# A change to a kernel

A Trainium2 kernel in raw Bass. Each change is traced through the code before it is run; then its result is given, and at the end why.

## The inputs

From the reference program:

~~~python
kernel_name = 'mk_early_fusion_embed_d1_tok_img768_r4_d04811'
~~~

The reference program's inputs, by name, type and shape:

~~~text
x: float32 [32, 3, 224, 224]
x_txt: int32 [32, 128]
itok_BS_0_4095: int32 [32, 128]
L0_tok_ln1_g: float32 [768]
L0_tok_ln1_b: float32 [768]
L0_tok_W_proj: float32 [768, 192]
L0_tok_b_proj: float32 [192]
L0_tok_ln2_g: float32 [192]
L0_tok_ln2_b: float32 [192]
L0_tok_pos_embedding: float32 [1, 197, 192]
L0_tok_cls_token: float32 [1, 1, 192]
L0_txt_token_has_int: float32 [50257]
L0_txt_token_signed_norm: float32 [50257]
L0_txt_token_log_norm: float32 [50257]
L0_txt_token_is_zero: float32 [50257]
L0_txt_token_is_one: float32 [50257]
L0_txt_token_is_pow2: float32 [50257]
L0_txt_var_family_onehot: float32 [1024, 64]
L0_txt_var_family_id: int32 [1024]
L0_txt_var_outer_norm: float32 [1024]
L0_txt_var_inner_norm: float32 [1024]
L0_txt_var_has_outer: float32 [1024]
L0_txt_var_has_inner: float32 [1024]
L0_txt_var_group_id: int32 [1024]
L0_txt_ln_g: float32 [85]
L0_txt_ln_b: float32 [85]
L0_txt_W1: float32 [85, 64]
L0_txt_b1: float32 [64]
L0_txt_W2: float32 [64, 192]
L0_txt_b2: float32 [192]
L0_txt_scale: float32 []
L0_attn_gamma: float32 [192]
L0_attn_W_in: float32 [384, 192]
L0_attn_b_in: float32 [384]
L0_attn_conv_w: float32 [384, 4]
L0_attn_A: float32 [384, 16]
L0_attn_Bp: float32 [384, 16]
L0_attn_C: float32 [384, 16]
L0_attn_W_out: float32 [192, 384]
L0_attn_b_out: float32 [192]
L0_ffn_Ws: float32 [192, 8]
L0_ffn_bs: float32 [8]
L0_ffn_W1: float32 [8, 192, 768]
L0_ffn_b1: float32 [8, 768]
L0_ffn_W2: float32 [8, 768, 192]
L0_ffn_b2: float32 [8, 192]
~~~

## The kernel

This version passes the check below. Parts that the changes do not touch are left out, as marked.

~~~python
from contextlib import ExitStack
import concourse.bass as bass
from concourse import mybir
F32 = mybir.dt.float32
I32 = mybir.dt.int32
ALU = mybir.AluOpType
ACT = mybir.ActivationFunctionType
AX = mybir.AxisListType
B = 32
D = 192
HD = D // 2
IMG, PATCH, CH = 224, 16, 3
GRID = IMG // PATCH
NIMG = GRID * GRID
TXT = 128
L = 1 + NIMG + TXT
NCHUNK, Q = 4, 82
LP = NCHUNK * Q
# ... lines 19 to 34 left out
NVAR = 1024
NF = 64
# ... lines 37 to 40 left out
XROWS = NEX * CAP + SPARE * 128
ROW = D + 4
FAR = 1 << 20
EPS = 1e-5
HR = D + 6
NB = 4
KT = 128
KR = D - KT
WE = FF + FF // 2
GB = 8
# ... lines 51 to 56 stand in the diff
    n = 1
    for s in shape[1:]:
        n *= s
    v = t[0:shape[0], 0:n]
    if len(shape) == 3:
        v = v.rearrange("p (a b) -> p a b", a=shape[1])
    return v
def embed_images(nc, io, dr, keep):
    with ExitStack() as ctx:
        def sb(name, shape, dt=F32):
            return ctx.enter_context(nc.sbuf_tensor(name, shape, dt))
        def sem(name):
            return ctx.enter_context(nc.semaphore(name))
        R = GP_ROWS
# ... lines 71 to 79 stand in the diff
        g2 = sb("g2", [R, D])
        b2 = sb("b2", [R, D])
        pos = sb("pos", [R, GRID, D])
        NY = 3
        yg = [sb(f"yg{j}", [R, GRID, HR]) for j in range(NY)]
        st = sb("st1", [R, GRID, 2, 6])
        mx = [sb(f"mx1{j}", [R, GRID]) for j in range(2)]
        ve = [sb(f"ve1{j}", [R, GRID]) for j in range(2)]
        dev = sb("dev1", [R, GRID, 4])
        d2 = sb("d21", [R, GRID])
        m2 = sb("m21", [R, GRID])
        rs = [sb(f"rs1{j}", [R, GRID]) for j in range(2)]
        nb = [sb(f"nb1{j}", [R, GRID]) for j in range(2)]
        sty = sb("sty", [R, GRID, 6])
        muy = sb("muy", [R, GRID])
        dfy = sb("dfy", [R, GRID])
        vey = sb("vey", [R, GRID])
        rsy = sb("rsy", [R, GRID])
# ... lines 98 to 107 stand in the diff
        x_std = sem("x_std")
        x_sqrt = sem("x_sqrt")
        x_rstd = sem("x_rstd")
        x_normed = sem("x_normed")
# ... lines 112 to 121 left out
        tick = keep["tick"]
        y_out = [sem("y_out_first"), sem("y_out_rest")]
        assert NGRP == NY + 1
        pos_in = sem("pos_in")
# ... lines 126 to 168 stand in the diff
        @block.gpsimd
        def _(pool):
            pool.memset(keep["ident"][:], 0.0).then_inc(const, 1)
            pool.memset(keep["before"][:], 1.0).then_inc(const, 1)
# ... lines 173 to 175 left out
            pool.affine_select(out=keep["ident"][:], in_=keep["ident"][:], compare_op=ALU.not_equal, fill=1.0,
                               base=0, pattern=[[-1, 128]], channel_multiplier=1).then_inc(const, 1)
            pool.affine_select(out=keep["before"][:], in_=keep["before"][:], compare_op=ALU.is_gt, fill=0.0,
                               base=0, pattern=[[1, 128]], channel_multiplier=-1).then_inc(const, 1)
# ... lines 180 to 191 stand in the diff
                                        ).then_inc(gath, 16)
# ... lines 193 to 217 stand in the diff
            def root(g):
                act.wait_ge(x_std, g + 1)
                act.activation(rs[g % 2][:], ve[g % 2][:], ACT.Sqrt).then_inc(x_sqrt, 1)
            def normalise(g, w, j):
                act.activation(xc[j][:], xg[g % 2][:, :, bass.ds(w * PATCH, PATCH)], ACT.Identity,
# ... lines 223 to 233 left out
            def steps(g, lo, hi):
                with act.Fori(lo, hi) as p:
                    for j in range(2):
                        take(g * GRID + 2 * p + j, j)
                        normalise(g, 2 * p + 2 + j, j)
            root(0)
# ... lines 240 to 250 stand in the diff
                    root_y(g - 1)
                steps(g, EARLY, GRID // 2 - 1)
                for j in range(2):
                    take(g * GRID + GRID - 2 + j, j)
# ... lines 255 to 265 left out
        def _(pe):
            def turn(i, j):
# ... lines 268 to 270 left out
                for k in range(KC):
                    t = pe.transpose(ps_t[j][k // 3][:, k % 3, :], flat[:, k * 128:(k + 1) * 128],
                                     keep["ident"][0:R, 0:R])
                t.then_inc(turned, 1)
            def project(i, j):
                pe.wait_ge(turned_out, i + 3)
                pe.wait_ge(y_taken, i + 1)
                for k in range(KC):
                    m = pe.matmul(ps_y[j][:], xt[j][:, k, :], wg[:, k, :], start=(k == 0), stop=(k == KC - 1))
                m.then_inc(projected, 1)
# ... lines 281 to 290 stand in the diff
                for j in range(2):
                    turn(2 * p + 1 + j, 1 - j)
                    project(2 * p + j, j)
            turn(n - 1, 1)
# ... lines 295 to 297 left out
        def _(dve):
# ... lines 299 to 303 left out
            def x_arrived(g, n):
                loads = sum(((n == 0) if i < 2 else CH) * GB for i in range(g % 2, g + 1, 2))
                dve.wait_ge(x_in[g % 2][n], 16 * loads)
            def x_stats(g, w):
                half = CH * PATCH // 2
                for k in range(2):
                    dve.bn_stats(st[:, bass.ds(w, 1), k, :].rearrange("r a b -> r (a b)"),
                                 xg[g % 2][:, k * half:(k + 1) * half, bass.ds(w * PATCH, PATCH)])
            def x_moments(g):
# ... lines 313 to 319 left out
                link(dve.tensor_tensor(dev[:], q[:, :, :, 1], mx[g % 2][:, :].unsqueeze(2).to_broadcast([R, GRID, 4]),
# ... lines 321 to 343 left out
            def y_col(g, w):
                return yg[g % NY][:, bass.ds(w, 1), 0:D].rearrange("r a d -> r (a d)")
# ... lines 346 to 358 left out
            def scale_add(g, w, n):
                for a in range(n):
                    dve.wait_ge(y_mid, g * GRID + w + a + 1)
                    r = y_col(g, w + a)
                    dve.scalar_tensor_tensor(out=r, in0=r, scalar=rsy[:, bass.ds(w + a, 1)], in1=col(pos, w + a),
                                             op0=ALU.mult, op1=ALU.add).then_inc(y_scaled, 1)
            def scale_stats(g, w, n):
                dve.wait_ge(y_scaled, g * GRID + w + n)
                hold(dve, tick)
                for a in range(n):
                    dve.bn_stats(yg[g % NY][:, bass.ds(w + a, 1), D:HR].rearrange("r a d -> r (a d)"),
                                 y_col(g, w + a)).then_inc(row_done, 1)
            def steps(g, lo, hi, more=False, scale=0, w0=0):
                with dve.Fori(lo, hi) as p:
                    w = scale * p + (w0 - scale * lo)
                    for j in range(2):
                        y_take(g, 2 * p + j, j)
                        if more:
                            x_stats(g + 1, 2 * p + GRID - 2 * LATE + j)
                        if scale:
                            (scale_mul, scale_add)[j](g - 1, w, scale)
# ... lines 380 to 395 stand in the diff
            link(dve.tensor_tensor(bias1[:], bias1[:], ps_b[:], ALU.add))
            for g in range(NGRP):
                more = g + 1 < NGRP
                if g >= NY:
                    dve.wait_ge(y_out[g - NY], 16 * GB)
# ... lines 401 to 403 left out
                for n in range(2):
# ... lines 405 to 407 left out
                    steps(g, n, n + 1, more, 2 if g and n >= EARLY else 0, 2 * (n - EARLY))
# ... lines 409 to 411 left out
                    if not g:
                        dve.wait_ge(pos_in, 16 * (GB + 2))
                        part = pos[:, n * GRID // 2:(n + 1) * GRID // 2, :]
                        link(dve.tensor_tensor(part, part, b2[:, :].unsqueeze(1).to_broadcast([R, GRID // 2, D]), ALU.add))
                if more and g:
                    x_arrived(g + 1, 1)
                if not g:
                    link(dve.tensor_tensor(cls_row[:, 0:D], cls[:, 0, :], cls[:, 1, :], ALU.add))
                    link(dve.bn_stats(cls_row[:, D:HR], cls_row[:, 0:D]))
                    dve.sem_inc(cls_ok, 1)
                steps(g, 2, LATE, more, 2 if g else 0, 2 * (2 - EARLY))
# ... lines 423 to 425 left out
                steps(g, LATE, GRID // 2, False, 3 if g else 0, 2 * (LATE - EARLY))
# ... lines 427 to 434 left out
def embed_text(nc, io, dr, keep):
    with ExitStack() as ctx:
        def sb(name, shape, dt=F32):
            return ctx.enter_context(nc.sbuf_tensor(name, shape, dt))
        def sem(name):
            return ctx.enter_context(nc.semaphore(name))
        tk = keep["tk"][:, :].rearrange("p (b f) -> p b f", f=6)
        vr = keep["vr"][:, :].rearrange("p (b f) -> p b f", f=70)
        vri = keep["vr"][:, :].bitcast(I32).rearrange("p (b f) -> p b f", f=70)
# ... lines 444 to 448 left out
        mo = sb("mo", [128, B, 4 * NF + 2])
        sel = sb("sel", [128, B, 2, NF])
        pk = sb("pk", [128, HB, 4 * NF])
        ps4 = sb("ps4", [128, B, 4])
        pc = sb("pc", [128, B, 2])
        io64 = sb("io64", [128, NF])
# ... lines 455 to 468 left out
        ht = [sb(f"htt{j}", [NF + 1, 4, 128]) for j in range(2)]
        ot = [sb(f"ott{j}", [128, 4, HR]) for j in range(4)]
        w1 = sb("w1t", [FEAT, NF])
        w2 = sb("w2t", [NF + 1, D])
        sc = sb("sct", [NF + 1, 1])
        lg = sb("lgt", [FEAT, 1])
        lb = sb("lbt", [FEAT, 1])
        bb = sb("bbt", [NF, 1])
# ... lines 477 to 479 left out
        pp = [bank(nc, ctx, f"pp{j}", [128, 512]) for j in range(2)]
        pt = [bank(nc, ctx, f"pt{j}", [FEAT, 4, 128]) for j in range(2)]
        po = [bank(nc, ctx, f"po{j}", [128, 2, 256]) for j in range(2)]
        ph = [bank(nc, ctx, f"ph{j}", [128, 512]) for j in range(2)]
        w_in = sem("tw_in")
# ... lines 485 to 506 left out
        tables = MixerTables(nc, io, dr, keep, sb, sem)
        block = ctx.enter_context(nc.Block())
        T = "L0_txt_"
        wi, wo = keep["wi"], keep["wo"]
        @block.sync
        def _(sp):
            tables.load(sp)
            sp.dma_start(w1[:], io[T + "W1"]).then_inc(w_in, 16)
            sp.dma_start(w2[0:NF, :], io[T + "W2"]).then_inc(w_in, 16)
            sp.dma_start(w2[NF:NF + 1, :], io[T + "b2"].unsqueeze(0)).then_inc(w_in, 16)
            sp.dma_start(sc[:], io[T + "scale"].partition_broadcast(NF + 1)).then_inc(w_in, 16)
            with nc.allow_non_contiguous_dma(reason="one value per partition"):
                sp.dma_start(lg[:], io[T + "ln_g"].unsqueeze(1)).then_inc(w_in, 16)
                sp.dma_start(lb[:], io[T + "ln_b"].unsqueeze(1)).then_inc(w_in, 16)
                sp.dma_start(bb[:], io[T + "b1"].unsqueeze(1)).then_inc(w_in, 16)
                sp.dma_start(gam[:], io["L0_attn_gamma"].rearrange("(k p) -> p k", p=HD)).then_inc(p_in, 16)
            sp.dma_start(win_row[:, :, :], io["L0_attn_W_in"].rearrange("(k p) d -> p k d", p=128)).then_inc(p_in, 16)
            sp.dma_start(wi[HD:HD + 1, 1, :], io["L0_attn_b_in"].unsqueeze(0)).then_inc(p_in, 16)
# ... lines 525 to 527 left out
            hv = dr["h0"].rearrange("(b t) d -> t b d", t=LP)
            for n in range(NG4):
# ... lines 530 to 532 left out
                sp.dma_start(hv[1 + NIMG:L, 4 * n:4 * n + 4, :], ot[n % 4][:]).then_inc(stored[n % 2], 16)
# ... lines 534 to 536 left out
        def _(pool):
            pool.iota(io64[:], pattern=[[1, NF]], base=0, channel_multiplier=0,
# ... lines 539 to 542 left out
            for j in range(2):
                pool.memset(ht[j][NF:NF + 1, :, :], 1.0).then_inc(iot, 1)
# ... lines 545 to 548 left out
        def _(dve):
# ... lines 550 to 560 left out
            ts(tf[:, :], keep["tid"][:, :], 2.5, None, ALU.is_gt)
# ... lines 562 to 564 left out
            def inputs(u):
                s = slice(u * HB, (u + 1) * HB)
                def bc(ap):
                    return ap.unsqueeze(2).to_broadcast([128, HB, NF])
                cols = io64[:, :].unsqueeze(1).to_broadcast([128, HB, NF])
                tt(sel[:, s, 0, :], vri[:, s, 68:69].to_broadcast([128, HB, NF]), cols, ALU.is_equal)
                link(tt(sel[:, s, 1, :], bc(ff[:, s, 1]), cols, ALU.is_equal))
                tt(mo[:, s, 0:NF], vr[:, s, 0:NF], bc(va[:, s]), ALU.mult)
                link(tt(sel[:, s, 1, :], sel[:, s, 1, :], bc(va2[:, s]), ALU.mult))
                tt(mo[:, s, NF:2 * NF], vr[:, s, 0:NF], bc(tlv[:, s]), ALU.mult)
                tt(mo[:, s, 2 * NF:3 * NF], sel[:, s, 1, :], bc(va[:, s]), ALU.mult)
                tt(mo[:, s, 3 * NF:4 * NF], sel[:, s, 1, :], bc(tlv[:, s]), ALU.mult)
                dve.tensor_copy(mo[:, s, 4 * NF], va[:, s])
                dve.tensor_copy(mo[:, s, 4 * NF + 1], tlv[:, s]).then_inc(mo_ready, 1)
            def sums(u):
                for b in range(u * HB, (u + 1) * HB):
                    dve.wait_ge(summed, b + 2)
                    p = pp[b % 2]
                    tt(pk[:, b % HB, :].rearrange("p (g c f) -> p g c f", g=2, c=2),
                       p[:, 0:4 * NF].rearrange("p (g c f) -> p g c f", g=2, c=2),
                       sel[:, b, :, :].unsqueeze(2).to_broadcast([128, 2, 2, NF]), ALU.mult)
                    dve.tensor_copy(pc[:, b, :], p[:, 4 * NF:4 * NF + 2]).then_inc(sum_taken, 1)
# ... lines 587 to 636 left out
            dve.wait_ge(w_in, 16 * 7)
# ... lines 638 to 647 left out
        def _(act):
            for u in range(NU):
                s = slice(u * HB, (u + 1) * HB)
                act.activation(ft[:, s, 5:5 + NF + 4], vr[:, s, 0:NF + 4], ACT.Copy).then_inc(ft_copied, 1)
# ... lines 652 to 668 left out
            act.wait_ge(w_in, 16 * 7)
# ... lines 670 to 698 left out
        def _(pe):
            ident = keep["ident"]
# ... lines 701 to 729 left out
            pe.wait_ge(w_in, 16 * 7)
# ... lines 731 to 758 left out
class MixerTables:
    def __init__(self, nc, io, dr, keep, sb, sem):
        self.nc, self.io, self.dr, self.keep = nc, io, dr, keep
# ... lines 762 to 780 left out
        io = self.io
# ... lines 782 to 785 left out
    def store(self, sp):
        dr, keep, out = self.dr, self.keep, self.out
        sp.wait_ge(self.done_k, 1)
        sp.dma_start(dr["kd"].rearrange("(k p) n -> p k n", p=EB), self.kr[:]).then_inc(out, 16)
        sp.dma_start(dr["lamd"].rearrange("(k p n) -> p k n", p=EB, n=NS), self.lam[:]).then_inc(out, 16)
        sp.dma_start(dr["c2d"].rearrange("(k p n) -> p k n", p=EB, n=NS), self.c2[:]).then_inc(out, 16)
        sp.wait_ge(out, 48)
        with self.nc.allow_non_contiguous_dma(reason="one value per partition"):
            sp.dma_start(keep["lamc"][:], dr["lamd"].rearrange("(g p) -> p g", p=128)).then_inc(out, 16)
            sp.dma_start(keep["c2c"][:], dr["c2d"].rearrange("(g p) -> p g", p=128)).then_inc(out, 16)
        sp.wait_ge(out, 80)
    def constants(self, pool):
        keep, iot, mex = self.keep, self.consts, self.mex
# ... lines 799 to 827 left out
    def work(self, pool):
# ... lines 829 to 841 left out
        tt(ex[:].rearrange("p k n q -> p (k n) q"),
           self.lam[:].rearrange("p k n -> p (k n)").unsqueeze(2).to_broadcast([EB, NBLK * NS, Q]),
           self.mex[:, :].unsqueeze(1).to_broadcast([EB, NBLK * NS, Q]), ALU.mult).then_inc(self.argument, 1)
# ... lines 845 to 872 left out
def hold(eng, tick):
    eng.sem_inc(tick, 1)
def normalise_in(nc, io, dr, keep, xn):
    with ExitStack() as ctx:
        def sb(name, shape, dt=F32):
            return ctx.enter_context(nc.sbuf_tensor(name, shape, dt))
        def sem(name):
            return ctx.enter_context(nc.semaphore(name))
# ... lines 881 to 904 left out
        def tokens(n):
            lo, hi = PARTS4[n]
# ... lines 907 to 915 left out
        def _(sp):
            hv = dr["h0"].rearrange("(p t) d -> p t d", t=Q)
            for n in range(len(PARTS4)):
                lo, hi = tokens(n)
                sp.dma_start(h[:, lo:hi, :], hv[:, lo:hi, :]).then_inc(h_in[n], 16)
# ... lines 921 to 927 left out
        def _(dve):
# ... lines 929 to 934 left out
            def moments(n):
                lo, hi = tokens(n)
# ... lines 937 to 945 left out
                ts(vv[:, 0, lo:hi], vv[:, 1, lo:hi], EPS, None, ALU.add).then_inc(var_ok, 1)
            def scales(n):
                lo, hi = tokens(n)
# ... lines 949 to 1052 left out
def mix(nc, io, dr, keep, xn):
    with ExitStack() as ctx:
        def sb(name, shape, dt=F32):
            return ctx.enter_context(nc.sbuf_tensor(name, shape, dt))
        def sem(name):
            return ctx.enter_context(nc.semaphore(name))
# ... lines 1059 to 1098 left out
        def _(sp):
# ... lines 1100 to 1110 left out
            def body(k, last):
                for g in range(3, NG):
                    load(k, g, start(k) + 2 * (g - 2))
                if not last:
                    for g in range(3):
                        load(k + 1, g, start(k) + 2 * (NG - 2 + g))
                for m, (kind, n) in enumerate(unit_order(last)):
                    if kind == "T":
                        t0 = sum(TU[:n])
                        sp.wait_ge(free[m % 2], start(k) // 2 + m // 2 + 3)
                        hold(sp, tick_s)
                        sp.dma_start(dr["yd"][bass.ds(k * EB, EB), t0 * CB:(t0 + TU[n]) * CB],
                                     yt[n % NYT][:, 0:TU[n], :].rearrange("e t c -> e (t c)")
                                     ).then_inc(stored[n % NYT], 16)
# ... lines 1125 to 1132 left out
        def _(pool):
# ... lines 1134 to 1137 left out
            pool.tensor_tensor(mc[:], own[:, :].unsqueeze(1).to_broadcast([128, NBLK * NG, GE]),
                               c2c[:, :].unsqueeze(2).to_broadcast([128, NBLK * NG, GE]), ALU.mult).then_inc(setup, 1)
            pool.wait_ge(setup, 6)
            pool.sem_inc(inter, 4)
            with pool.Fori(0, NBLK) as k:
                for g in range(NG):
# ... lines 1144 to 1148 left out
                    pool.tensor_tensor(bd[g % 2][:], rr[g % 2][:, :].unsqueeze(1).to_broadcast([128, GE, Q]),
                                       mc[:, bass.ds(n, 1), :].rearrange("p a e -> p (a e)").unsqueeze(2)
                                       .to_broadcast([128, GE, Q]), ALU.mult).then_inc(bd_ok, 1)
        def read_unit(eng, copy, k, first, m, kind, n):
            who = m % 2
            eng.wait_ge(unit, first + m + 1)
# ... lines 1155 to 1160 left out
            elif kind == "I":
                g = n // 2
                eng.wait_ge(st_ok, k * NG + g + 1)
# ... lines 1164 to 1166 left out
            else:
                q = n % NYT
                eng.wait_ge(stored[q], 16 * (k * (len(TU) // NYT) + n // NYT + 1))
# ... lines 1170 to 1172 left out
        def _(act):
# ... lines 1174 to 1196 left out
            def body(k, last):
                for m, (kind, n) in enumerate(unit_order(last)):
                    if m % 2 == 0:
                        read_unit(act, copy, k, start(k), m, kind, n)
                        if kind == "I" and n // 2 + 2 < NG:
                            tables(k, n // 2 + 2)
                        if not last and kind == "T" and n in (4, 10):
                            tables(k + 1, 0 if n == 4 else 1)
# ... lines 1205 to 1208 left out
        def _(dve):
# ... lines 1210 to 1237 left out
            def body(k, last):
                for m, (kind, n) in enumerate(unit_order(last)):
                    if m % 2 == 0:
                        continue
                    if m == IU + (1 if last else 5):
                        add(k, NG - 2)
                        add(k, NG - 1)
                    read_unit(dve, dve.tensor_copy, k, start(k), m, kind, n)
                    if kind == "I":
                        g = n // 2
                        if g >= 1:
                            carry(k, g - 1)
                        if g >= 2:
                            add(k, g - 2)
                        if g == NG - 1:
                            carry(k, g)
# ... lines 1254 to 1257 left out
        def _(pe):
            ident = keep["ident"]
            def bank(before, m):
                pe.wait_ge(free[m % 2], before // 2 + m // 2 + 1)
                return pa[m % 4]
# ... lines 1263 to 1272 left out
            def turn_states(k, g):
# ... lines 1274 to 1277 left out
                pe.transpose(pst[:, :, :].rearrange("s b c -> s (b c)"), sm[g % 2][:], ident[:]).then_inc(st_ok, 1)
# ... lines 1279 to 1294 left out
            def body(k, last):
                for who in range(2):
                    pe.wait_ge(free[who], start(k) // 2 + 2)
                for m, (kind, n) in enumerate(unit_order(last)):
                    if m == IU + (0 if last else 4):
                        reach(k, NG - 2)
                        reach(k, NG - 1)
                    if kind == "X":
                        input_unit(k + 1, start(k), m, n)
                    elif kind == "I":
                        g = n // 2
                        if n % 2 == 0:
                            pe.wait_ge(p_ok, k * NG + g + 1)
                        p = bank(start(k), m)
                        for i in range(4):
                            e = 4 * (n % 2) + i
                            mm = pe.matmul(p[:, i, :], x[:, g * GE + e, :], cols(g % 3, e), start=True, stop=True)
                        mm.then_inc(unit, 1)
                        if n % 2:
                            if g >= 1:
                                turn_states(k, g - 1)
                            if g >= 2:
                                reach(k, g - 2)
                            if g == NG - 1:
                                turn_states(k, g)
                    else:
                        if n == 0:
                            pe.wait_ge(added, 2 * (k * NG + NG) + 2)
                        p = bank(start(k), m)
                        for i in range(TU[n]):
                            tr = pe.transpose(p[0:EB, i, :], y[:, sum(TU[:n]) + i, :], ident[:])
                        tr.then_inc(unit, 1)
# ... lines 1327 to 1329 left out
def project_route(nc, io, dr, keep, late):
    with ExitStack() as ctx:
        def sb(name, shape, dt=F32):
            return ctx.enter_context(nc.sbuf_tensor(name, shape, dt))
        def sem(name):
            return ctx.enter_context(nc.semaphore(name))
# ... lines 1336 to 1356 left out
        lo = sb("lo", [CB, TG, NEX])
# ... lines 1358 to 1398 left out
        w_in = sem("w6_in")
# ... lines 1400 to 1434 left out
        w1, w2, b1, b2 = late["w1"], late["w2"], late["b1"], late["b2"]
# ... lines 1436 to 1440 left out
        def empty_rows(eng, experts):
            eng.wait_ge(xs_z, 2)
            eng.wait_ge(tail_ok, 1)
            for e in experts:
                first = eng.value_load(ei[0:1, e:e + 1], min_val=0, max_val=XROWS - 128)
                eng.dma_start(dr["xs"][bass.ds(first, 128), :], xs0[:]).then_inc(emptied, 16)
# ... lines 1447 to 1479 left out
        def _(pool):
# ... lines 1481 to 1488 left out
            pool.memset(xs0[:, ROW - 1:ROW].bitcast(I32), FAR).then_inc(xs_z, 1)
# ... lines 1490 to 1508 left out
        def _(act):
            act.dma_start(ws[:, 0, :], io["L0_ffn_Ws"][0:HD, :]).then_inc(w_in, 16)
            act.dma_start(ws[:, 1, :], io["L0_ffn_Ws"][HD:D, :]).then_inc(w_in, 16)
            act.dma_start(bs[:], io["L0_ffn_bs"].partition_broadcast(CB)).then_inc(w_in, 16)
            act.dma_start(bo[:], io["L0_attn_b_out"].partition_broadcast(CB)).then_inc(w_in, 16)
            act.dma_start(b1row[:], io["L0_ffn_b1"].rearrange("e (c p) -> (e c) p", p=128)).then_inc(w_in, 16)
            act.wait_ge(xs_z, 2)
            act.dma_start(dr["xs"][NEX * CAP:NEX * CAP + SPARE * 128, :].rearrange("(p n) d -> p n d", p=128),
                          xs0[:, :].unsqueeze(1).to_broadcast([128, SPARE, ROW])).then_inc(spared, 16)
            act.dma_start(b2[:, :], io["L0_ffn_b2"].rearrange("e d -> (e d)").partition_broadcast(128)).then_inc(wl, 16)
# ... lines 1519 to 1536 left out
            def body(g, par, first):
                for q in range(PG):
                    residual(g, q)
                    if not (first and q == 0):
                        take(PG * g + q - 1, (q - 1) % 2)
                    if not first and q == 0:
                        root_of(g - 1, TG)
                    if not first and q == 2:
                        exp_of(g - 1, TG)
# ... lines 1546 to 1558 left out
        def _(pe):
            ident, ones = keep["ident"], keep["ones"]
# ... lines 1561 to 1588 left out
            def body(g, par, first):
                for q in range(PG):
                    p = PG * g + q
                    project(p, g, q)
                    if q:
                        turn(p - 1, par, q - 1)
                    elif not first:
                        turn(p - 1, (par - 1) % 3, PG - 1)
                    if q > 1:
                        logits(p - 2, g, par, q - 2)
                    elif not first:
                        logits(p - 2, g - 1, (par - 1) % 3, PG - 2 + q)
                    if q == 2 and not first:
                        rank(g - 1, TG)
            pe.wait_ge(iot, 5)
            pe.wait_ge(w_in, 80)
            for k in range(2):
                pe.matmul(pc[0:HD, :], ones[0:HD, 0:HD], ws[:, k, :], start=(k == 0), stop=(k == 1))
            pe.transpose(pb1[:, :], b1row[:], ident[0:NEX * FC, 0:NEX * FC]).then_inc(wsum, 1)
# ... lines 1608 to 1622 left out
        def _(dve):
# ... lines 1624 to 1643 left out
            link(ts(pad[:, Q - HALO:Q], pcol[:, 0:1].to_broadcast([CB, HALO]), float(FAR), None, ALU.mult))
            link(ts(orow[:], orf[:], pcol[:, 1:2], None, ALU.add))
            dve.wait_ge(wsum, 1)
            dve.tensor_copy(b1[:], pb1[:, :])
            link(stt(out=ws[:], in0=pc[0:HD, :].unsqueeze(1).to_broadcast([HD, 2, NEX]), scalar=-1.0 / D, in1=ws[:],
                     op0=ALU.mult, op1=ALU.add))
            dve.sem_inc(tab_ok, 1)
            def finish(g, par, q):
                p = PG * g + q
                dve.wait_ge(hb_ok, p + 1)
                tt(hb[q][:], hb[q][:], bo[:, :].unsqueeze(1).to_broadcast([CB, 2, D]), ALU.add).then_inc(biased, 1)
# ... lines 1655 to 1682 left out
            def route2(g, par, n, t0, mask, c):
                def bc(a):
                    return a.unsqueeze(2).to_broadcast([CB, n, NEX])
# ... lines 1686 to 1693 left out
                c(g, tt(lo[:, 0:n, :], lo[:, 0:n, :], bs[:, :].unsqueeze(1).to_broadcast([CB, n, NEX]), ALU.add))
# ... lines 1695 to 1697 left out
                c(g, stt(out=scr[:, 0:n, :], in0=dl[:, 0:n, :], scalar=0.0,
                         in1=w8[:, :].unsqueeze(1).to_broadcast([CB, n, NEX]), op0=ALU.is_ge, op1=ALU.mult))
                c(g, dve.tensor_reduce(mx[:, 0:n], scr[:, 0:n, :], AX.X, ALU.max))
                c(g, tt(mx[:, 0:n], mx[:, 0:n], pad[:, bass.ds(t0, n)], ALU.add))
                c(g, tt(em(oh), scr[:, 0:n, :].rearrange("c t e -> c e t"),
                        mx[:, 0:n].unsqueeze(1).to_broadcast([CB, NEX, n]), ALU.is_equal))
                c(g, dve.tensor_tensor_scan(inc[:, 0:NEX * n], mask[:].rearrange("c e t -> c (e t)"),
                                            oh[:, 0:NEX * n], 0.0, ALU.mult, ALU.add))
                c(g, tt(em(incb), em(inc), base[:, :].unsqueeze(2).to_broadcast([CB, NEX, n]), ALU.add))
                dve.tensor_copy(base[:], em(incb)[:, :, n - 1]).then_inc(oh_ok, 1)
            def route3(g, par, n, t0, c):
# ... lines 1709 to 1711 left out
                c(g, tt(em(rk), em(pr), ecap[:, :].unsqueeze(2).to_broadcast([CB, NEX, n]), ALU.add))
# ... lines 1713 to 1718 left out
                dve.tensor_copy(row[par][:, 0:n, D + 3].bitcast(I32), orow[:, bass.ds(t0, n)])
# ... lines 1720 to 1722 left out
            def body(g, par, first):
                c = Chain()
                finish(g, par, 0)
                if not first:
                    route1(g - 1, (par - 1) % 3, TG, stats(g - 1, (par - 1) % 3, PG - 1), c)
                finish(g, par, 1)
                stats(g, par, 0)
                if not first:
                    route2(g - 1, (par - 1) % 3, TG, TG * (g - 1), mask8, c)
                finish(g, par, 2)
                stats(g, par, 1)
                if not first:
                    route3(g - 1, (par - 1) % 3, TG, TG * (g - 1), c)
                finish(g, par, 3)
                stats(g, par, 2)
            dve.sem_inc(rows_ok, 1)
            groups(dve, body)
# ... lines 1740 to 1757 left out
            ends = tend[0:1, :].unsqueeze(1).to_broadcast([1, NTILE, NEX])
            link(tt(cmp_[:], tie[:, :].unsqueeze(2).to_broadcast([1, NTILE, NEX]), ends, ALU.is_ge))
# ... lines 1760 to 1766 left out
def experts(nc, io, dr, keep, late, out):
    with ExitStack() as ctx:
        def sb(name, shape, dt=F32):
            return ctx.enter_context(nc.sbuf_tensor(name, shape, dt))
        def sem(name):
            return ctx.enter_context(nc.semaphore(name))
        w1, w2, b1, b2, te = late["w1"], late["w2"], late["b1"], late["b2"], late["te"]
        xr = [sb(f"xr{j}", [128, ROW]) for j in range(NB)]
        z = [sb(f"z7{j}", [128, D + KR]) for j in range(NB)]
        zt = [sb(f"zt7{j}", [128, 2, 128]) for j in range(NB)]
        wc = [sb(f"wc{j}", [128, WE]) for j in range(NB)]
        w2c = [sb(f"w2c{j}", [128, FC, D]) for j in range(2)]
        bc = [sb(f"bc{j}", [128, FC]) for j in range(NB)]
        ht = [sb(f"ht7{j}", [128, FC, 128]) for j in range(NB)]
        ob = [sb(f"ob{j}", [128, D]) for j in range(NB)]
        yb = [sb(f"yb{j}", [128, D]) for j in range(NB)]
        oi = [sb(f"oi{j}", [128, 1], I32) for j in range(NB)]
        pz = ctx.enter_context(nc.psum_tensor("pz7", [128, 2, 512], F32))[:, :, 0:D - KR].rearrange(
            "p h (k t) -> p h k t", k=2)
        ph = [bank(nc, ctx, f"ph7{c}", [128, 2, 128]) for c in range(4)]
        py = [bank(nc, ctx, f"py7{h}", [128, D]) for h in range(2)]
        x_in = [sem(f"x7_in{j}") for j in range(NB)]
# ... lines 1789 to 1799 left out
        tickp = keep["tick_p"]
        tick_d = keep["tick_d"]
        tick_s = keep["tick_s"]
        block = ctx.enter_context(nc.Block())
# ... lines 1804 to 1816 stand in the diff
                first = sp.value_load(late["tb"][0:1, bass.ds(i, 1)], min_val=0, max_val=XROWS - 128)
                sp.wait_ge(o_ok, i + 1)
                hold(sp, tick_s)
                sp.dma_start(xr[j][:], dr["xs"][bass.ds(first, 128), :]).then_inc(x_in[j], 16)
            sp.sem_inc(o_ok, NB)
            steps(sp, load)
        @block.gpsimd
        def _(pool):
            bound = pool.to_reg(B * L - 1)
            def send(i, j, use):
                pool.wait_ge(o_ok, i + NB + 1)
# ... lines 1828 to 1830 left out
            steps(pool, send)
            for j in range(NB):
                pool.wait_ge(sent[j], 16 * len(range(j, N, NB)))
        @block.scalar
        def _(act):
# ... lines 1836 to 1840 left out
            def body(i, j, use):
                ex = act.value_load(te[0:1, bass.ds(i, 1)], min_val=0, max_val=NEX - 1)
                act.wait_ge(y_ok, 2 * i + 2)
                hold(act, tick)
                act.copy(w2c[j % 2][:], w2[:, :, bass.ds(ex * D, D)]).then_inc(act_ok, 1)
                for chunks, ready in (((0, 1), 28), ((4, 5), 28), ((2, 3), 30)):
                    if chunks[0] == 4 and (not isinstance(i, int) or i < N - 1):
                        take(i + 1, (j + 1) % NB)
                    act.wait_ge(hid, 10 * i + ready)
                    for c in chunks:
                        act.activation(ht[j][:, c, :], ph[c % 4][:, c // 4, :], ACT.Gelu, bias=bc[j][:, c:c + 1]
                                       ).then_inc(act_ok, 1)
            act.activation(ht[0][:, 0, 0:1], keep["ident"][:, 0:1], ACT.Gelu)
# ... lines 1854 to 1856 left out
            steps(act, body)
        @block.vector
        def _(dve):
            def normal(i, j, use):
                dve.wait_ge(x_in[j], 16 * (use + 1))
                dve.wait_ge(turned, 2 * i + 2)
                dve.tensor_scalar(z[j][:, 0:D], xr[j][:, 0:D], xr[j][:, D:D + 1], xr[j][:, D + 1:D + 2],
                                  ALU.subtract, ALU.mult).then_inc(z_ok, 1)
                dve.tensor_scalar(z[j][:, D:D + KR], xr[j][:, KT:D], xr[j][:, D:D + 1], xr[j][:, D + 1:D + 2],
                                  ALU.subtract, ALU.mult).then_inc(z_ok, 1)
            def finish(i, j, use):
# ... lines 1868 to 1870 left out
                if not isinstance(use, int) or use > 0:
                    dve.wait_ge(sent[j], 16 * use)
                dve.tensor_copy(oi[j][:], xr[j][:, ROW - 1:ROW].bitcast(I32))
# ... lines 1874 to 1878 left out
            def stage_weights(i, j):
                ex = dve.value_load(te[0:1, bass.ds(i, 1)], min_val=0, max_val=NEX - 1)
                dve.wait_ge(hid, 10 * i + 10)
                hold(dve, tick_d)
                dve.tensor_copy(bc[j][:], b1[:, bass.ds(ex * FC, FC)]).then_inc(wc_ok, 1)
# ... lines 1884 to 1899 stand in the diff
            ident = keep["ident"]
            def turn(i, j):
                pe.wait_ge(z_ok, 2 * i + 2)
                pe.wait_ge(zt_ok, i + 1)
                for k in range(2):
                    for h in range(2):
                        r = slice(h * KR, (h + 1) * KR)
                        t = pe.matmul(pz[:, h, k, :], z[j][r, k * KT:(k + 1) * KT], ident[r, r],
# ... lines 1908 to 1925 left out
            def body(i, j, use):
                pe.wait_ge(zt_ok, i + 2)
                pe.wait_ge(wc_ok, 2 * i + 2)
                pe.wait_ge(act_ok, 7 * i + 5)
                for part in range(2):
                    for c in (0, 4):
                        m0 = first(j, c, part, 0, c + part == 0, False)
                        m1 = first(j, c + 1, part, 1, c + part == 0, False)
                m0.then_inc(hid, 1)
                m1.then_inc(hid, 1)
                pe.wait_ge(act_ok, 7 * i + 7)
                for part in range(2):
                    m0 = first(j, 2, part, 0, part == 0, False)
                    m1 = first(j, 3, part, 1, part == 0, False)
                m0.then_inc(hid, 1)
                m1.then_inc(hid, 1)
                pe.wait_ge(hid, 10 * i + 22)
                for c in (0, 4):
                    first(j, c + 1, 0, 0, False, True).then_inc(hid, 1)
                    first(j, c, 0, 1, False, True).then_inc(hid, 1)
                pe.wait_ge(hid, 10 * i + 24)
                first(j, 3, 0, 0, False, True).then_inc(hid, 1)
                first(j, 2, 0, 1, False, True).then_inc(hid, 1)
                if not isinstance(i, int) or i < N - 1:
                    turn(i + 1, (j + 1) % NB)
                if not isinstance(i, int) or i > 0:
                    second(i - 1, (j - 1) % NB)
# ... lines 1953 to 1957 left out
            steps(pe, body)
            second(N - 1, (N - 1) % NB)
WLOADS = 16 * (4 * NEX + 1)
def build(nc, io, out):
    def dram(name, shape):
        return nc.dram_tensor(name, shape, F32).ap()
    dr = {"h0": dram("h0", (B * LP, HR)), "xs": dram("xs", (XROWS, ROW)), "var_tab": dram("var_tab", (NVAR, 70)),
          "kd": dram("kd", (E, KREV)), "lamd": dram("lamd", (E * NS,)), "c2d": dram("c2d", (E * NS,)),
          "yd": dram("yd", (E, Q * CB))}
    with ExitStack() as ctx:
        def sb(name, shape, dt=F32):
            return ctx.enter_context(nc.sbuf_tensor(name, shape, dt))
        keep = {"ident": sb("ident", [128, 128]), "before": sb("before", [128, 128]), "ones": sb("ones", [128, 128]),
# ... lines 1971 to 1979 left out
                "outputs_sent": [ctx.enter_context(nc.semaphore(f"outputs_sent{j}")) for j in range(NB)]}
        with ExitStack() as early:
            def esb(name, shape, dt=F32):
                return early.enter_context(nc.sbuf_tensor(name, shape, dt))
            keep |= {"shift": esb("shift", [128, 128]), "tk": esb("tk", [128, B * 6]), "vr": esb("vr", [128, B * 70]),
                     "tid": esb("tid", [128, B], I32), "vid": esb("vid", [128, B], I32)}
            embed_images(nc, io, dr, keep)
            embed_text(nc, io, dr, keep)
        with nc.sbuf_tensor("xn", [HD + 1, 2, B, HALO + LP], F32) as xn:
            normalise_in(nc, io, dr, keep, xn)
            mix(nc, io, dr, keep, xn)
        late = {"w1": sb("w1e", [128, NEX * WE]), "b1": sb("b1e", [128, NEX * FC]), "w2": sb("w2e", [128, FC, NEX * D]),
                "b2": sb("b2e", [128, NEX * D]), "te": sb("te", [1, NTILE], I32),
                "tb": sb("tb", [1, NTILE], I32)}
        project_route(nc, io, dr, keep, late)
        experts(nc, io, dr, keep, late, out)
_TOK = ["token_has_int", "token_signed_norm", "token_log_norm", "token_is_zero", "token_is_pow2", "token_is_one"]
def kernel(**inputs):
# ... lines 1998 to 2003 left out
    named["tok_tab"] = _np.stack([_np.asarray(inputs["L0_txt_" + k]) for k in _TOK], axis=1)
    arrays, io = {}, {}
# ... lines 2006 to 2008 left out
        io[name] = nc.dram_tensor(f"in_{name}", a.shape, _mybir.dt.from_np(a.dtype), kind="ExternalInput").ap()
# ... lines 2010 to 2013 left out
~~~

## The check

Each version is built for the chip and then run in the instruction-level simulator with its race detector on. The run must end, and the outputs must be finite and agree with the reference within bounds. A version can fail by a data race, a semaphore race, a deadlock, NaN or inf, wrong values, a read of memory that it has not written, or a refusal by the build. The simulator fills memory that was never written with NaN and refuses most reads of bytes that still belong to an earlier tile.

## Change 1, to the kernel above

~~~diff
--- before.py
+++ after.py
@@ -51,6 +51,7 @@
 GP_ROWS = GB * GRID
 NGRP = B // GB
 PD = PATCH * PATCH * CH
+BORDER = (0, 4, 1, 5, 2, 6, 3, 7)
 KC = PD // 128
 def bank(nc, ctx, name, shape):
     t = ctx.enter_context(nc.psum_tensor(name, [128, 512], F32))
@@ -71,9 +72,9 @@
         xg = [sb(f"xg{j}", [R, CH * PATCH, IMG]) for j in range(2)]
         xc = [sb(f"xc{j}", [R, CH * PATCH, PATCH]) for j in range(2)]
         xt = [sb(f"xt{j}", [128, KC, R]) for j in range(2)]
-        wp = sb("wp", [128, KC, D])
-        g1 = sb("g1", [128, KC])
-        b1 = sb("b1", [128, KC])
+        wp = sb("wp", [128, 2, CH, D])
+        g1 = sb("g1", [128, 2, CH])
+        b1 = sb("b1", [128, 2, CH])
         b1w = sb("b1w", [128, KC, R])
         wg = sb("wg", [128, KC, D])
         bias1 = sb("bias1", [R, D])
@@ -98,10 +99,16 @@
         cls = sb("cls", [B, 2, D])
         cls_row = sb("cls_row", [B, HR])
         zrow = sb("zrow", [B, HALO * HR])
+        idr = sb("idr", [B, 2, TXT], I32)
+        idf = sb("idf", [B, 2, TXT])
+        vt = sb("vt", [128, NVAR // 128, 70])
+        vcol = sb("vcol", [128, 4, NVAR // 128])
+        vint = sb("vint", [128, 2, NVAR // 128], I32)
         ps_t = [[bank(nc, ctx, f"ps_t{j}{k}", [128, 3, R]) for k in range(2)]
                 for j in range(2)]
         ps_y = [bank(nc, ctx, f"ps_y{j}", [R, D]) for j in range(2)]
         ps_b = bank(nc, ctx, "ps_b", [R, D])
+        ps_i = bank(nc, ctx, "ps_i", [TXT, 2, B])
         x_in = [[sem(f"x_in{j}{n}") for n in range(2)] for j in range(2)]
         w_in = sem("w_in")
         w_ready = sem("w_ready")
@@ -126,43 +133,58 @@
         cls_ok = sem("cls_ok")
         step = sem("step1")
         const = sem("const1")
-        ids_in = sem("ids_in")
+        ids = sem("token_ids")
         gath = keep["gathered"]
-        tab = sem("tab")
+        tab = sem("var_tab")
+        IDS_IN, IDS_FLOAT, IDS_TURNED, IDS_READY = 32, 33, 34, 36
+        COLS_IN, TAB_MADE, TAB_STORED = 16 * 7, 16 * 7 + 2, 16 * 8 + 2
         misc = sem("misc")
         block = ctx.enter_context(nc.Block())
         xv = io["x"].rearrange("b c (h p) w -> b h c p w", p=PATCH)
-        wv = io["L0_tok_W_proj"].rearrange("(f c) d -> c f d", c=CH)
-        gv = io["L0_tok_ln1_g"].rearrange("(f c) -> c f", c=CH)
-        bv = io["L0_tok_ln1_b"].rearrange("(f c) -> c f", c=CH)
+        wv = io["L0_tok_W_proj"].rearrange("(n p c) d -> p n (c d)", p=128, c=CH)
+        gv = io["L0_tok_ln1_g"].rearrange("(n p c) -> p n c", p=128, c=CH)
+        bv = io["L0_tok_ln1_b"].rearrange("(n p c) -> p n c", p=128, c=CH)
         posv = io["L0_tok_pos_embedding"]
         h0 = dr["h0"]
         PIECES = ((0, 8), (8, GRID))
-        W_LOADS = 3 * KC + 3
+        W_LOADS = 6
         @block.sync
         def _(sp):
-            for g in range(2):
-                if g:
-                    sp.wait_ge(x_in[0][0], 16 * GB)
-                    sp.wait_ge(w_in, 16 * W_LOADS)
-                for b in range(GB):
-                    sp.dma_start(xg[g][b * GRID:(b + 1) * GRID, :, :].rearrange("r (c p) w -> r c (p w)", c=CH),
+            def whole(g):
+                for b in BORDER:
+                    sp.dma_start(xg[g][b:R:GB, :, :].rearrange("r (c p) w -> r c (p w)", c=CH),
                                  xv[g * GB + b].rearrange("h c p w -> h c (p w)")).then_inc(x_in[g % 2][0], 16)
+            whole(0)
+            sp.dma_start(vt[:, :, 0:NF], io["L0_txt_var_family_onehot"].rearrange("(p j) f -> p j f", p=128)
+                          ).then_inc(tab, 16)
+            for n, name in enumerate(["var_outer_norm", "var_inner_norm", "var_has_outer", "var_has_inner"]):
+                sp.dma_start(vcol[:, n, :], io["L0_txt_" + name].rearrange("(p j) -> p j", p=128)).then_inc(tab, 16)
+            for n, name in enumerate(["var_family_id", "var_group_id"]):
+                sp.dma_start(vint[:, n, :], io["L0_txt_" + name].rearrange("(p j) -> p j", p=128)).then_inc(tab, 16)
+            for b in BORDER:
+                sp.dma_start(pos[b:R:GB, :, :].rearrange("r w d -> r (w d)"),
+                             posv[0, 1:1 + NIMG, :].rearrange("(h w) d -> h (w d)", w=GRID)).then_inc(pos_in, 16)
+            sp.dma_start(cls[:, 0, :], posv[0, 0, :].partition_broadcast(B)).then_inc(pos_in, 16)
+            sp.dma_start(cls[:, 1, :], io["L0_tok_cls_token"][0, 0, :].partition_broadcast(B)).then_inc(pos_in, 16)
+            whole(1)
+            sp.wait_ge(tab, TAB_MADE)
+            sp.dma_start(dr["var_tab"].rearrange("(p j) f -> p (j f)", p=128), vt[:].rearrange("p j f -> p (j f)")
+                          ).then_inc(tab, 16)
             for g in range(2, NGRP):
                 for n, (lo, hi) in enumerate(PIECES):
                     sp.wait_ge(x_normed, GRID * (g - 2) + hi)
-                    for b in range(GB):
+                    for b in BORDER:
                         for c in range(CH):
-                            sp.dma_start(xg[g % 2][b * GRID:(b + 1) * GRID, c * PATCH:(c + 1) * PATCH,
+                            sp.dma_start(xg[g % 2][b:R:GB, c * PATCH:(c + 1) * PATCH,
                                                    lo * PATCH:hi * PATCH],
                                          xv[g * GB + b][:, c, :, lo * PATCH:hi * PATCH]).then_inc(x_in[g % 2][n], 16)
             for g in range(NGRP):
                 for lo, hi in ((0, GRID),) if g + 1 < NGRP else ((0, GRID // 2), (GRID // 2, GRID)):
                     sp.wait_ge(row_done, GRID * g + hi)
-                    for b in range(GB):
+                    for b in BORDER:
                         row = (g * GB + b) * LP + 1
                         sp.dma_start(h0[row:row + NIMG, :].rearrange("(h w) d -> h (w d)", w=GRID)[:, lo * HR:hi * HR],
-                                     yg[g % NY][b * GRID:(b + 1) * GRID, lo:hi, :].rearrange("r w d -> r (w d)")
+                                     yg[g % NY][b:R:GB, lo:hi, :].rearrange("r w d -> r (w d)")
                                      ).then_inc(y_out[min(g, 1)], 16)
             sp.wait_ge(y_out[0], 16 * GB)
             sp.wait_ge(y_out[1], 16 * GB * NGRP)
@@ -180,12 +202,12 @@
             pool.affine_select(out=keep["shift"][:], in_=keep["shift"][:], compare_op=ALU.not_equal, fill=1.0,
                                base=-1, pattern=[[1, 128]], channel_multiplier=-1).then_inc(const, 1)
             pool.memset(zrow[:], 0.0).then_inc(misc, 1)
-            pool.wait_ge(ids_in, 32)
+            pool.wait_ge(ids, IDS_READY)
             for b in range(B):
                 pool.indirect_dma_start(keep["tk"][:, b * 6:(b + 1) * 6], None, io["tok_tab"],
                                         bass.IndirectOffsetOnAxis(ap=keep["tid"][:, b:b + 1], axis=0)
                                         ).then_inc(gath, 16)
-            pool.wait_ge(tab, 16 * 7)
+            pool.wait_ge(tab, TAB_STORED)
             for b in range(B):
                 pool.indirect_dma_start(keep["vr"][:, b * 70:(b + 1) * 70], None, dr["var_tab"],
                                         bass.IndirectOffsetOnAxis(ap=keep["vid"][:, b:b + 1], axis=0)
@@ -193,25 +215,14 @@
             pool.wait_ge(gath, 16 * 2 * B)
         @block.scalar
         def _(act):
-            for k in range(KC):
-                c, p0 = k // 2, (k % 2) * 128
-                act.dma_start(wp[:, k, :], wv[c, p0:p0 + 128, :]).then_inc(w_in, 16)
+            for n, name in enumerate(("x_txt", "itok_BS_0_4095")):
+                act.dma_start(idr[:, n, :], io[name]).then_inc(ids, 16)
+            act.dma_start(wp[:, :, :, :].rearrange("p n c d -> p n (c d)"), wv).then_inc(w_in, 16)
+            with nc.allow_non_contiguous_dma(reason="per-feature vectors of a few values"):
+                act.dma_start(g1[:], gv).then_inc(w_in, 16)
+                act.dma_start(b1[:], bv).then_inc(w_in, 16)
             for tile, name in ((bias1, "L0_tok_b_proj"), (g2, "L0_tok_ln2_g"), (b2, "L0_tok_ln2_b")):
                 act.dma_start(tile[:], io[name].partition_broadcast(R)).then_inc(w_in, 16)
-            with nc.allow_non_contiguous_dma(reason="per-feature vectors of a few values"):
-                for k in range(KC):
-                    c, p0 = k // 2, (k % 2) * 128
-                    act.dma_start(g1[:, k:k + 1], gv[c, p0:p0 + 128].unsqueeze(1)).then_inc(w_in, 16)
-                    act.dma_start(b1[:, k:k + 1], bv[c, p0:p0 + 128].unsqueeze(1)).then_inc(w_in, 16)
-                act.dma_start(keep["tid"][:], io["x_txt"].rearrange("b s -> s b")).then_inc(ids_in, 16)
-                act.dma_start(keep["vid"][:], io["itok_BS_0_4095"].rearrange("b s -> s b")).then_inc(ids_in, 16)
-                vt = dr["var_tab"]
-                act.dma_start(vt[:, 0:NF], io["L0_txt_var_family_onehot"]).then_inc(tab, 16)
-                for n, name in enumerate(["var_outer_norm", "var_inner_norm", "var_has_outer", "var_has_inner"]):
-                    act.dma_start(vt[:, NF + n:NF + n + 1], io["L0_txt_" + name].unsqueeze(1)).then_inc(tab, 16)
-                for n, name in enumerate(["var_family_id", "var_group_id"]):
-                    act.dma_start(vt[:, NF + 4 + n:NF + 5 + n].bitcast(I32), io["L0_txt_" + name].unsqueeze(1)
-                                  ).then_inc(tab, 16)
             act.wait_ge(misc, 1)
             act.dma_start(h0.rearrange("(b t) d -> b t d", t=LP)[:, L:LP, :].rearrange("b t d -> b (t d)"),
                           zrow[:]).then_inc(misc, 16)
@@ -240,11 +251,6 @@
             act.wait_ge(x_rstd, 1)
             normalise(0, 0, 0)
             normalise(0, 1, 1)
-            for b in range(GB):
-                act.dma_start(pos[b * GRID:(b + 1) * GRID, :, :].rearrange("r w d -> r (w d)"),
-                              posv[0, 1:1 + NIMG, :].rearrange("(h w) d -> h (w d)", w=GRID)).then_inc(pos_in, 16)
-            act.dma_start(cls[:, 0, :], posv[0, 0, :].partition_broadcast(B)).then_inc(pos_in, 16)
-            act.dma_start(cls[:, 1, :], io["L0_tok_cls_token"][0, 0, :].partition_broadcast(B)).then_inc(pos_in, 16)
             for g in range(NGRP):
                 steps(g, 0, EARLY)
                 if g:
@@ -281,10 +287,14 @@
             pe.sem_inc(turned_out, 2)
             pe.sem_inc(y_taken, 2)
             pe.wait_ge(const, 7)
+            pe.wait_ge(ids, IDS_FLOAT)
+            for n in range(2):
+                t = pe.transpose(ps_i[:, n, :], idf[:, n, :], keep["ident"][0:B, 0:B])
+            t.then_inc(ids, 1)
             turn(0, 0)
             pe.wait_ge(w_ready, 1)
             for k in range(KC):
-                m = pe.matmul(ps_b[:], b1w[:, k, :], wp[:, k, :], start=(k == 0), stop=(k == KC - 1))
+                m = pe.matmul(ps_b[:], b1w[:, k, :], wp[:, k % 2, k // 2, :], start=(k == 0), stop=(k == KC - 1))
             m.then_inc(bias_mm, 1)
             n = NGRP * GRID
             with pe.Fori(0, n // 2 - 1) as p:
@@ -380,16 +390,25 @@
                         y_stat(g, 2 * p + j)
                     if scale:
                         scale_stats(g - 1, w, scale)
+            dve.wait_ge(ids, IDS_IN)
+            dve.tensor_copy(idf[:], idr[:]).then_inc(ids, 1)
+            dve.wait_ge(ids, IDS_TURNED)
+            dve.tensor_copy(keep["tid"][:], ps_i[:, 0, :]).then_inc(ids, 1)
+            dve.tensor_copy(keep["vid"][:], ps_i[:, 1, :]).then_inc(ids, 1)
             x_arrived(0, 0)
             with dve.Fori(0, GRID // 7) as i:
                 for a in range(7):
                     x_stats(0, 7 * i + a)
             x_moments(0)
             x_scales(0)
+            dve.wait_ge(tab, COLS_IN)
+            dve.tensor_copy(vt[:, :, NF:NF + 4], vcol[:].rearrange("p n j -> p j n")).then_inc(tab, 1)
+            dve.tensor_copy(vt[:, :, NF + 4:NF + 6].bitcast(I32), vint[:].rearrange("p n j -> p j n")).then_inc(tab, 1)
             dve.wait_ge(w_in, 16 * W_LOADS)
             for k in range(KC):
-                dve.tensor_scalar(wg[:, k, :], wp[:, k, :], g1[:, k:k + 1], None, ALU.mult)
-                dve.tensor_copy(b1w[:, k, :], b1[:, k:k + 1].to_broadcast([128, R]))
+                c, n = k // 2, k % 2
+                dve.tensor_scalar(wg[:, k, :], wp[:, n, c, :], g1[:, n, c:c + 1], None, ALU.mult)
+                dve.tensor_copy(b1w[:, k, :], b1[:, n, c:c + 1].to_broadcast([128, R]))
             link(dve.memset(muy[:], 0.0))
             dve.sem_inc(w_ready, 1)
             dve.wait_ge(bias_mm, 1)
@@ -1804,13 +1823,14 @@
         N = NTILE
         HEAD = NB + (N - 1) % NB + NB * ((N - 1) % NB == 0)
         assert (N - HEAD - 1) % NB == 0
-        def steps(eng, body):
+        def steps(eng, body, tail=1):
             for i in range(HEAD):
                 body(i, i % NB, i // NB)
-            with eng.Fori(0, (N - HEAD - 1) // NB) as p:
+            with eng.Fori(0, (N - HEAD - tail) // NB) as p:
                 for j in range(HEAD, HEAD + NB):
                     body(NB * p + j, j % NB, p + j // NB)
-            body(N - 1, (N - 1) % NB, (N - 1) // NB)
+            for i in range(N - tail, N):
+                body(i, i % NB, i // NB)
         @block.sync
         def _(sp):
             def load(i, j, use):
@@ -1884,16 +1904,18 @@
                 dve.tensor_copy(wc[j][:], w1[:, bass.ds(ex * WE, WE)]).then_inc(wc_ok, 1)
             def body(i, j, use):
                 if not isinstance(i, int) or i < N - 1:
-                    normal(i + 1, (j + 1) % NB, use + (j + 1) // NB)
                     stage_weights(i + 1, (j + 1) % NB)
+                if not isinstance(i, int) or i < N - 2:
+                    normal(i + 2, (j + 2) % NB, use + (j + 2) // NB)
                 if not isinstance(i, int) or i > 0:
                     finish(i - 1, (j - 1) % NB, use - (1 if j == 0 else 0))
             dve.sem_inc(y_ok, 4)
             dve.sem_inc(y_b, 2)
             dve.wait_ge(keep["wl"], WLOADS)
             normal(0, 0, 0)
+            normal(1, 1, 0)
             stage_weights(0, 0)
-            steps(dve, body)
+            steps(dve, body, 1 + NB)
             finish(N - 1, (N - 1) % NB, (N - 1) // NB)
         @block.tensor
         def _(pe):
~~~

### Trace

1. Hunks, in order:
   - `BORDER` is a permutation of 0..7.
   - `wp`, `g1`, `b1` become `[128, 2, CH, ..]`.
   - New SBUF: `idr`, `idf`, `vt`, `vcol`, `vint`. New PSUM bank: `ps_i`.
   - Semaphores `ids` and `tab` get staged thresholds; `W_LOADS` becomes 6.
   - SP block: image rows use partitions `b:R:GB`; the variable table, `pos` and `cls` loads move in; the table store is added.
   - Pool waits change to `IDS_READY` and `TAB_STORED`.
   - ACT loads shrink, and its `pos`/`cls` loads go.
   - PE gains two transposes, and the bias matmul indexes `wp` anew.
   - DVE gains id copies and table copies and indexes the weights anew.
   - Experts: `steps` gets `tail`; DVE normalises two tiles ahead.

2. Row mapping. R = 8*14 = 112. Image b fills partitions b, b+8, ..., b+104, that is r = 8h+b. The load `xg[g][b:R:GB, :, :]`, the `pos[b:R:GB, :, :]` load and the store from `yg[g % NY][b:R:GB, lo:hi, :]` share this map, so each patch row h meets its own position and returns to its own `h0` row. The printed compute lines take all R rows alike. The stride is in dim 0 of a DMA pattern; the Trainium skill's DMA page faults only later dims that step partitions. The eight DMAs of a group write disjoint partitions, so their lack of completion order is harmless.

3. `x_in` counts. `whole(0)` adds 8*16 = 128 to `x_in[0][0]`; `whole(1)` the same to `x_in[1][0]`. `x_arrived(0,0)` wants 16*8 = 128. For g=2, n=0, loads = 8+24 = 32, and three DMAs per image give 24 more. For n=1, loads = 24. All agree. The removed SP waits on `x_in[0][0]` and `w_in` guarded no buffer: `xg[1]` has no earlier reader in this block. The reload at g=2 still has `sp.wait_ge(x_normed, GRID * (g - 2) + hi)`.

4. Does the new SP wait on `tab` form a cycle? SP issues seven table loads (1+4+2) before any wait: 112 = `COLS_IN`. DVE then adds 1+1, giving 114 = `TAB_MADE`. SP stores and adds 16, giving 130 = `TAB_STORED`. Before its copies DVE needs ids, group 0 and the roots of group 0. ACT can serve the roots; nothing there needs SP's g=2 loads. No cycle. Each threshold can be met only once all earlier increments are in, since each later increment sits behind the previous wait; an early partial DMA count cannot satisfy 112.

5. Table contents. Row = 8p+j on the load `"(p j) f -> p j f"`, on `vcol`/`vint` and on the store `"(p j) f -> p (j f)"`. NVAR/128 = 8. Columns 0..63 come by DMA, 64..67 from `vcol`, 68..69 from `vint` as I32: all 70 are written before the store. The copy shapes are [128,8,4] and [128,8,2] on both sides. Pool gathers from `var_tab` only after 130.

6. Ids chain. ACT loads two rows: 32. DVE copies to `idf`: 33. PE waits for `const` 7 and 33, transposes twice, and the second increments: 34. The Trainium skill's TensorE page says matmuls complete in program order, so the first transpose is also done. DVE then copies to `tid` and `vid`: 36, Pool's threshold. Could Pool's wait block `const`? Its memsets and selects are issued before `pool.wait_ge(ids, IDS_READY)`, so not. Transpose operands: `idf[:, n, :]` is [32,128], identity [32,32], output [128,32] fp32. The DVE page makes integers exact below 2^24. The variable ids are named up to 4095; the token id range is not printed, though ids are gather rows into a table.

7. PSUM. `ps_t` takes 4 banks, `ps_y` 2, `ps_b` 1, `ps_i` 1: 8 of 8. `embed_text` itself uses `pp`, `pt`, `po`, `ph`, two each, which is all 8, so nothing held across phases occupies a bank. `ps_i` is read after 34 and written by nothing else, so no collision.

8. Space. New bytes per partition: 1024+1024+2240+128+64 = 4480. The printed tensors of the block come near 160 KB and the printed kept ones near 12 KB; the rest is not printed. The limit is about 208 KiB, so the growth is small.

9. Weights. Old feature order is pixel f and channel c, index 3f+c, with k = 2c+half. New: f = 128n+p, so `"(n p c) d -> p n (c d)"` puts it at `wp[p, n, c]`. DVE uses `c, n = k // 2, k % 2` and PE uses `wp[:, k % 2, k // 2, :]`: the same pairs. `g1[:, n, c:c+1]` is [128,1]. Loads on `w_in`: 1+2+3 = 6, and DVE waits 96.

10. `pos_in`: 8+2 loads, DVE waits 16*10 = 160. The moved loads precede every SP wait, and `pos` and `cls` have no earlier reader.

11. `steps` with tail 5. The Fori makes (N-HEAD-5)/4 trips, one fewer than the default, ending at tile N-6; tiles N-5..N-1 follow as integers. Every tile is met once. The last symbolic i gives `normal(N-4)`; integer N-3 gives `normal(N-1)`; N-2 and N-1 skip it. Tiles 0 and 1 are done beforehand, so all are normalised once, in order.

12. Does reading two ahead starve? `normal(i+2)` needs load(i+2), which waits `o_ok` i+3. It starts at 4, and `send`'s wait of i+NB+1 fits one increment per finish, so finish(i-2) is needed, and DVE ran it in body i-1. At i=2: `normal(4, 0, 1)` waits for `x_in[0]` = 32; load(4) needs `o_ok` 5, that is finish(0), done in body 1. No cycle.

13. `turned` for `normal(i+2)` is 2i+6. Its starting value is in omitted lines. A start of 8 means turn(i-2). Were it only 2, turn(i+1) in PE's body i would be needed, and that asks for `wc_ok` 2i+2, already given by `stage_weights(i)` in body i-1, and for ACT work resting on finish(i-4). Neither rests on what follows `normal(i+2)`.

14. Overwrites. `z[(i+2)%4]` last held tile i-2. With the start at 8 the `turned` wait orders that. `stage_weights(i+1)` keeps its `hid` wait of 10i+20 and, being first in the body, is not held behind `normal(i+2)`. `xr[(i+2)%4]` is reloaded only after finish(i-2), which follows normal(i-2) on DVE. PE's `z_ok` wait of 2i+2 is still filled in tile order.

15. Weighing. No failing line was found. The riskiest new accesses are the `var_tab` round trip, closed by `pool.wait_ge(tab, TAB_STORED)` at 130, and the earlier `normal(i+2)`, closed by its `x_in` wait and by finish(i-2) in the previous body. Residual doubt lies in the omitted start of `turned` and the strided partition DMAs. The forecast is a pass.

Verdict before the run: it passes the check (chance of passing: 82 in 100).

### Result

The version passed the check. It also gave the right result on a Trainium2 chip.

## Why change 1 passed

A near version deadlocked:

~~~text
DeadlockException: Deadlock detected!
simulate(): machine quiescent with 40 timeline(s) still parked — deadlock:
  The program has branches, so an instruction said to be still to come may never run.
  Core 0: DVE is stuck at I-13330 (FusedRegOps, just before kernel.py:1882): x7_in1 (Sem243) is 352 and must be >= 368. Everything found 
~~~

From that version to this one:

~~~diff
--- before.py
+++ after.py
@@ -1824,11 +1824,12 @@
         HEAD = NB + (N - 1) % NB + NB * ((N - 1) % NB == 0)
         assert (N - HEAD - 1) % NB == 0
-        def steps(eng, body):
+        def steps(eng, body, tail=1):
             for i in range(HEAD):
                 body(i, i % NB, i // NB)
-            with eng.Fori(0, (N - HEAD - 1) // NB) as p:
+            with eng.Fori(0, (N - HEAD - tail) // NB) as p:
                 for j in range(HEAD, HEAD + NB):
                     body(NB * p + j, j % NB, p + j // NB)
-            body(N - 1, (N - 1) % NB, (N - 1) // NB)
+            for i in range(N - tail, N):
+                body(i, i % NB, i // NB)
         @block.sync
         def _(sp):
@@ -1915,5 +1916,5 @@
             normal(1, 1, 0)
             stage_weights(0, 0)
-            steps(dve, body)
+            steps(dve, body, 1 + NB)
             finish(N - 1, (N - 1) % NB, (N - 1) // NB)
         @block.tensor
~~~

The riskiest new line is DVE's `if not isinstance(i, int) or i < N - 2:`. Inside this `eng.Fori` the index is not an int, so the guard is always true and `normal(i + 2, ...)` runs on every trip. The passing version is safe because `steps(dve, body, 1 + NB)` ends the loop at tile N-6. Its last symbolic call is therefore `normal(N-4)`, and tiles N-5 to N-1 run with integers, which the guard can test.

The near version kept `(N - HEAD - 1) // NB`, so its last symbolic i was N-2 and it called `normal(N)`, a tile that SP never loads. The message fits this exactly. `dve.wait_ge(x_in[j], 16 * (use + 1))` on `x7_in1` wanted 368 = 16·23, hence use 22, j 1, tile 89. The 352 = 16·22 found are the loads of tiles 1, 5, ..., 85. This gives N = 89 (inferred; `NTILE` is left out) and HEAD = 8. The near loop made 20 trips, tiles 8 to 87, and 87 + 2 = 89. The passing one makes 19 trips, tiles 8 to 83, and ends with `normal(85)`.

The deciding rule comes from the code: one `sp.dma_start` per tile below N, and a guard that is not tested on a loop register. The message confirms it.

The trace in hindsight. The forecast was right. Step 11 decided it: with tail 5 the loop ends at N-6, the last symbolic call is `normal(N-4)`, and integer N-3 gives `normal(N-1)`. With N = 89 these are 83, 85 and 88, matching the recount. Step 15 rests the pass on the `x_in` wait and finish(i-2) instead; the `x_in` wait is the one that hung in the near version.

Step 12 infers the `o_ok` increment in `finish` from left-out lines, and steps 13 and 14 leave the start value of `turned` open. The pass shows that this value works, without printing it; the strided partition DMAs are settled by the simulator and the chip run.

To carry over. When a software pipeline is made to look one tile further ahead, check whether the end guard is bypassed for a symbolic loop index, and if it is, that the loop's last symbolic trip plus the lookahead stays below the tile count.
